# A change to a kernel

A Trainium2 kernel in raw Bass. Each change is traced through the code before it is run; then its result is given, and at the end why.

## The inputs

The reference program's inputs, by name, type and shape:

~~~text
x: float32 [12500, 48]
src: int32 [200000]
dst: int32 [200000]
edge_attr_32: float32 [200000, 32]
edge_attr_48: float32 [200000, 48]
L0_gnn_W1: float32 [128, 128]
L0_gnn_b1: float32 [128]
L0_gnn_W2: float32 [128, 48]
L0_gnn_b2: float32 [48]
L1_gnn_eps: float32 [1]
~~~

## The kernel

This version passes the check below. Parts that the changes do not touch are left out, as marked.

~~~python
from contextlib import ExitStack
import concourse.bass as bass
from concourse import mybir
F32 = mybir.dt.float32
I32 = mybir.dt.int32
U32 = mybir.dt.uint32
ALU = mybir.AluOpType
ACT = mybir.ActivationFunctionType
AX = mybir.AxisListType
N = 12500
D = 48
DE = 32
H = 128
E = 200000
P = 128
TILES = 4
# ... lines 17 to 39 stand in the diff
        def sb(name, shape, dt=F32):
            return ctx.enter_context(nc.sbuf_tensor(name, shape, dt))
        def pb(name, shape, dt=F32):
            return ctx.enter_context(nc.psum_tensor(name, shape, dt))
        def sem(name):
            return ctx.enter_context(nc.semaphore(name))
        def sems(name, n):
            return [sem(f"{name}{k}") for k in range(n)]
        x1_dram = nc.dram_tensor("x1_dram", (N, D), F32, kind="Internal").ap()
        table = [nc.dram_tensor(f"table{n}_dram", (TROWS, D), F32, kind="Internal").ap() for n in range(2)]
        ident_sb = sb("ident_sb", [P, P])
        iota_sb = sb("iota_sb", [P, WIN])
        center_sb = sb("center_sb", [D, D])
        w1_dst = sb("w1_dst", [D, H])
        w2_sb = sb("w2_sb", [H, D])
        b1_sb = sb("b1_sb", [H, 1])
        b2_sb = sb("b2_sb", [P, D])
# ... lines 57 to 72 stand in the diff
        x_win = sb("x_win", [D, UNROLL, WIN])
        w_edge = sb("w_edge", [P, UNROLL, H])
        edgeT = sb("edgeT", [P, 2, GE])
        hT = sb("hT", [H, 2, GE])
# ... lines 77 to 92 stand in the diff
        earlier_sb = sb("earlier_sb", [P, P])
        spare_sb = sb("spare_sb", [P, 1])
# ... lines 95 to 100 left out
        ps_t = [pb(f"ps_t{k}", [P, GE]) for k in range(2)]
        ps_h = [pb(f"ps_h{k}", [H, GE]) for k in range(2)]
# ... lines 103 to 113 stand in the diff
        s_wide = sem("s_wide")
        s_windows = sem("s_windows")
# ... lines 116 to 122 stand in the diff
        s_x = sem("s_x")
        s_x1 = sem("s_x1")
        s_out = sem("s_out")
        N_CONST = 14
# ... lines 127 to 133 stand in the diff
                      "msg", "row", "same", "merged", "addend", "added", "step")
            return {w: sem(f"g{n}_{w}") for w in counts}
        S0, S1 = layer_sems(0), layer_sems(1)
        G0, G1 = general_sems(0), general_sems(1)
        block = ctx.enter_context(nc.Block())
        def wait_group(eng, s, i, u, back=0):
            if isinstance(i, int) and UNROLL * i + u - back < 0:
                return
            eng.wait_ge(s, i * UNROLL + (u - back + 1))
        def wait_count(eng, s, h, per, n):
# ... lines 144 to 167 stand in the diff
                sp.dma_start(idx[:, slot:slot + 2, :].rearrange("p g t -> p (g t)"),
                             src_tiles[:, bass.ds(i * (UNROLL * TILES) + h * 2 * TILES, 2 * TILES)]).then_inc(done, 16)
            def load_e32(done, half, slot):
                sp.dma_start(edge[:, slot:slot + 2, :, 2 * D:P].rearrange("p g t f -> p (g t) f"),
                             e32[bass.ds(half, 1), :, :].rearrange("a p (t f) -> (a p) t f", f=DE)).then_inc(done, 16)
            def load_e48(done, half, slot):
                sp.dma_start(e48_sb[:, slot:slot + 2, :, :].rearrange("p g t f -> p (g t f)"),
                             e48[bass.ds(half, 1), :, :].rearrange("a p n -> (a p) n")).then_inc(done, 16)
            load_idx(S0["idx"][0], 0, 0, 0)
# ... lines 177 to 205 stand in the diff
                def loads(h):
                    wait_count(sp, G["added"], h, 32 * TILES, 0)
                    sp.dma_start(idx[:, 0:2, :].rearrange("p g t -> p (g t)"),
                                 src_tiles[:, bass.ds(h * 2 * TILES, 2 * TILES)]).then_inc(G["idx"], 16)
                    (load_e48 if n else load_e32)(G["edges"], h, 0)
# ... lines 211 to 230 stand in the diff
        def _(pool):
            def gather(cols, rows_of, index, done):
# ... lines 233 to 239 stand in the diff
                    for t in range(TILES):
# ... lines 241 to 250 stand in the diff
                        pool.wait_ge(G["idx"], h * 16 + 16)
                        wait_count(pool, G["dst"], h, 2, u + 1)
                        pool.sem_inc(s_passed, 1)
                        for t in range(TILES):
                            gather(edge[:, u, t, D:2 * D], x1_dram if n else x, idx[:, u, t:t + 1], G["rows"])
                            if n == 0:
                                gather(edge[:, u, t, 0:D], x, dst_idx[:, t:t + 1], G["rows"])
                        for t in range(TILES):
                            wait_count(pool, G["addend"], h, 2 * TILES, u * TILES + t + 1)
                            pool.sem_inc(s_passed, 1)
                            pool.indirect_dma_start(out=table[n], in_=addend[:, :], in_offset=None, compute_op=ALU.add,
                                                    out_offset=bass.IndirectOffsetOnAxis(ap=target[:, :], axis=0),
                                                    ).then_inc(G["added"], 16)
                pool.wait_ge(G["table"], 16)
                peeled(pool, steps, HALVES)
            def general():
                for u in range(UNROLL):
                    pool.wait_ge(S0["rows"][u], 16 * TILES)
                general_layer(G0, 0)
                pool.wait_ge(s_x1, 16 * CHUNKS)
                general_layer(G1, 1)
            by_width(pool, general, windowed)
# ... lines 273 to 278 stand in the diff
                act.dma_start(dst[:, :], src).then_inc(s_const, 16)
            for u in range(UNROLL):
# ... lines 281 to 321 stand in the diff
                    nc.scalar.activation(edgeT[:, 0, :], ps_t[0][:, :], ACT.Copy).then_inc(G0["edgeT"], 1)
                    wait_count(act, G0["pre"], h, 2, u + 1)
                    nc.scalar.activation(hT[:, 0, :], ps_h[0][:, :], ACT.Relu, bias=b1_sb[:, :]).then_inc(G0["h"], 1)
            def general_steps1(h):
                for u in range(2):
                    wait_count(act, G1["sum"], h, 2, u + 1)
# ... lines 328 to 346 stand in the diff
                wait_group(pe, S["acc"], i, u, back=back + 1)
                wait_group(pe, S["msg"], i, u, back=back)
                v = (u - back) % UNROLL
                for t in range(TILES):
                    last = nc.tensor.matmul(ps_s[:, :], lhsT=msg[:, v % 2, t, :], rhs=edge[:, v, t, 0:WIN],
                                            start=(t == 0), stop=(t == TILES - 1))
                last.then_inc(S["seg"], 1)
            def output_layer(i, u, back):
                v = (u - back) % UNROLL
                wait_group(pe, S0["msg"], i, u, back=back + 1)
                wait_group(pe, S0["h"], i, u, back=back)
                for t in range(TILES):
# ... lines 359 to 366 stand in the diff
                    wait_group(pe, S0["onehot"], i, u)
                    wait_group(pe, S0["edgeT"], i, u, back=2)
                    pe.wait_ge(S0["rows"][u], i * (16 * TILES) + 16 * TILES)
                    for t in range(TILES):
                        last = nc.tensor.transpose(ps_t[u % 2][:, t * P:(t + 1) * P], edge[:, u, t, :], ident_sb[:, :])
                    last.then_inc(S0["trans"], 1)
                    nc.tensor.matmul(ps_a[:, :], lhsT=x_win[:, u, :], rhs=w1_dst[:, :], start=True, stop=True).then_inc(S0["awin"], 1)
                    if not first_group(i, u):
                        output_layer(i, u, 1)
                    wait_group(pe, S0["stat"], i, u)
                    wait_group(pe, S0["h"], i, u, back=2)
                    wait_group(pe, S0["edgeT"], i, u)
# ... lines 379 to 406 stand in the diff
                    wait_count(pe, G["dst"], h, 2, u + 1)
                    wait_count(pe, G["same"], h, 2 * TILES, n)
                    nc.tensor.transpose(ps_row, dst_f[:, t:t + 1].to_broadcast([P, P]), ident_sb[:, :]).then_inc(G["row"], 1)
# ... lines 410 to 413 left out
            def general_steps0(h):
                for u in range(2):
                    pe.wait_ge(G0["edges"], h * 16 + 16)
                    wait_count(pe, G0["rows"], h, 64 * TILES, (u + 1) * 32 * TILES)
                    for t in range(TILES):
                        last = nc.tensor.transpose(ps_t[0][:, t * P:(t + 1) * P], edge[:, u, t, :], ident_sb[:, :])
                    last.then_inc(G0["trans"], 1)
                    wait_count(pe, G0["edgeT"], h, 2, u + 1)
                    nc.tensor.matmul(ps_h[0][:, :], lhsT=w_full[:, :], rhs=edgeT[:, 0, :], start=True, stop=True).then_inc(G0["pre"], 1)
                    wait_count(pe, G0["h"], h, 2, u + 1)
                    for t in range(TILES):
                        last = nc.tensor.matmul(ps_m[:, t, :], lhsT=hT[:, 0, t * P:(t + 1) * P], rhs=w2_sb[:, :], start=True, stop=True)
                    last.then_inc(G0["msgp"], 1)
# ... lines 427 to 430 left out
            def general():
                pe.wait_ge(s_known, 2)
# ... lines 433 to 436 left out
        def _(dve):
            def linked(s):
                count = [0]
                def link(ins):
                    count[0] += 1
                    ins.then_inc(s, 1)
                    dve.wait_ge(s, count[0])
                return link
# ... lines 445 to 471 stand in the diff
                wait_group(dve, S["seg"], i, u, back=UNROLL - ahead)
                for t in range(TILES):
                    last = nc.vector.tensor_scalar(edge[:, (u + ahead) % UNROLL, t, 0:WIN], iota_sb[:, :],
                                                   rel[:, bass.ds(i * UNROLL + u + ahead, 1), t], None, ALU.is_equal)
                last.then_inc(S["onehot"], 1)
            def accumulate(S, n, i, u, back):
                first = dve.value_load(base_row[0:1, bass.ds(i * UNROLL + (u - back), 1)], min_val=0, max_val=N - WIN)
                wait_group(dve, S["acc"], i, u, back=back + 1)
                wait_group(dve, S["seg"], i, u, back=back)
                nc.vector.tensor_tensor(acc[n][0:D, bass.ds(first, WIN)], acc[n][0:D, bass.ds(first, WIN)], ps_s[:, :], ALU.add).then_inc(S["acc"], 1)
            def add_b2(done, slot):
                nc.vector.tensor_tensor(msg[:, slot, :, :], ps_m[:, :, :], b2_sb[:, :].unsqueeze(1).to_broadcast([P, TILES, D]),
                                        ALU.add).then_inc(done, 1)
            def offset_messages(i, u, back):
# ... lines 486 to 545 stand in the diff
                    count = [0]
                    def step(ins):
                        count[0] += 1
                        ins.then_inc(G["step"], 1)
                        wait_count(dve, G["step"], h, per_half[0], count[0])
                    for u in range(2):
                        dst_of = dst_t[:, bass.ds(h * (2 * TILES) + u * TILES, TILES)]
                        if n == 0:
                            step(nc.vector.tensor_scalar(dst_idx[:, :], dst_of, 0.0, None, ALU.add))
                        nc.vector.tensor_scalar(dst_f[:, :], dst_of, 0.0, None, ALU.add).then_inc(G["dst"], 1)
# ... lines 556 to 558 left out
                        else:
                            dve.wait_ge(G["edges"], h * 16 + 16)
                            wait_count(dve, G["rows"], h, 32 * TILES, (u + 1) * 16 * TILES)
                            nc.vector.tensor_tensor(pre1[:, 0, :, :], edge[:, u, :, D:2 * D], e48_sb[:, u, :, :], ALU.add).then_inc(G["sum"], 1)
                        for t in range(TILES):
                            m = u * TILES + t
                            wait_count(dve, G["dst"], h, 2, u + 1)
# ... lines 566 to 568 left out
                            step(nc.vector.tensor_tensor(same_earlier[:, :], same[:, :], earlier_sb[:, :], ALU.mult))
                            step(nc.vector.tensor_reduce(n_earlier[:, :], same_earlier[:, :], AX.X, ALU.add))
                            step(nc.vector.tensor_tensor(to_spare[:, :], spare_sb[:, :], dst_f[:, t:t + 1], ALU.subtract))
                            step(nc.vector.scalar_tensor_tensor(to_spare[:, :], n_earlier[:, :], 0.0, to_spare[:, :], ALU.is_gt, ALU.mult))
                            wait_count(dve, G["added"], h, 32 * TILES, 16 * m)
                            step(nc.vector.tensor_tensor(target[:, :], to_spare[:, :], dst_f[:, t:t + 1], ALU.add))
                            wait_count(dve, G["merged"], h, 2 * TILES, m + 1)
# ... lines 576 to 593 stand in the diff
                dve.wait_ge(s_xT, 16)
                general_layer(G0, S0, 0, link)
                dve.wait_ge(s_x1, 16 * CHUNKS)
                general_layer(G1, S1, 1, link)
            by_width(dve, general, windowed)
def kernel(**inputs):
# ... lines 600 to 602 left out
    x, src, dst = (np.asarray(inputs[k]) for k in ("x", "src", "dst"))
    e32, e48 = np.asarray(inputs["edge_attr_32"]), np.asarray(inputs["edge_attr_48"])
    def padded_rows(a, rows, fill):
        out = np.full((rows,) + a.shape[1:], fill, a.dtype)
        out[:a.shape[0]] = a
        return out
    def by_halves(a):
        f = a.shape[1]
# ... lines 611 to 624 stand in the diff
        "w2": np.asarray(inputs["L0_gnn_W2"]),
        "b1": np.asarray(inputs["L0_gnn_b1"]).reshape(H, 1),
        "b2": np.asarray(inputs["L0_gnn_b2"]).reshape(1, D),
        "eps": np.asarray(inputs["L1_gnn_eps"]).reshape(1, 1),
# ... lines 629 to 634 stand in the diff
    nc = bacc.Bacc("TRN2", target_bir_lowering=False, num_devices=1)
    args = [nc.dram_tensor(k, a.shape, mybir.dt.from_np(a.dtype), kind="ExternalInput").ap() for k, a in arrays.items()]
    out = nc.dram_tensor("out", (N, D), F32, kind="ExternalOutput").ap()
    build(nc, *args, out)
    return run_bass_kernel_spmd(nc, [arrays], core_ids=[0]).results[0]["out"]
~~~

## The check

Each version is built for the chip and then run in the instruction-level simulator with its race detector on. The run must end, and the outputs must be finite and agree with the reference within bounds. A version can fail by a data race, a semaphore race, a deadlock, NaN or inf, wrong values, a read of memory that it has not written, or a refusal by the build. The simulator fills memory that was never written with NaN and refuses most reads of bytes that still belong to an earlier tile. The race detector takes semaphore waits and drains, with what follows from them, as order. Queue order serves between TensorE's matmuls and transposes, except in the row-tile case below; on another engine it does not order a compute instruction's write after an earlier compute instruction's read, whatever the distance. It also counts as data races, when nothing orders them, two engines on one PSUM bank and 32-partition quadrant, reads included; two matmuls from different row tiles of one tiling mode into one bank and quadrant; and two Pool instructions in which different Q7 cores both read or both write the same 16 partitions, the cores being counted from each operand's start partition. A wait on an engine's compute instruction covers its earlier compute instructions. Most reads of SBUF or PSUM bytes last written under another tensor's name are refused, padding included.

## Change 1, to the kernel above

~~~diff
--- before.py
+++ after.py
@@ -17,23 +17,25 @@
 GE = P * TILES
 UNROLL = 4
 WIN = 48
-GROUPS = -(-E // (GE * UNROLL)) * UNROLL
-ITERS = GROUPS // UNROLL
-EPAD = GROUPS * GE
-HALVES = GROUPS // 2
-GP = GROUPS // 4
-BLK = 100
-NP = N // BLK
+GROUPS = -(-E // GE)
+ITERS = -(-GROUPS // UNROLL)
+LAST = GROUPS - 1 - (ITERS - 1) * UNROLL
+SLOTS = ITERS * UNROLL
+EPAD = SLOTS * GE
+HALVES = SLOTS // 2
 CHUNKS = 10
-CB = BLK // CHUNKS
-NBANKS = 4
+CN = N // CHUNKS
+CB = 10
+NP = CN // CB
+EARLY = CHUNKS - 1
+NORM_ITER = ITERS - 1 - EARLY
 ACCW = P * ITERS
 XROWS = N + 1
 TROWS = -(-(XROWS + P) // P) * P
 NORM_EPS = 1e-5
-assert NP * BLK == N and ACCW >= N and GP <= P and CB * D <= GE and WIN + D + DE == P
-assert 4 * GE + GROUPS * TILES + TROWS // P * D <= ACCW
-def build(nc, x, xT, src_tiles, dst_tiles, dst_groups, e32, e48, w1, w2, b1, b2, eps, ident, iota, center,
+assert CHUNKS * NP * CB == N and NP <= P and ACCW >= N and ITERS <= P and CB * D <= GE and WIN + D + DE == P
+assert UNROLL * GE + SLOTS * TILES + TROWS // P * D <= ACCW
+def build(nc, x, xT, src_tiles, dst_tiles, dst_groups, e32, e48, w1, w2, b1, b2, eps, ident, iota, center, normed,
           earlier, spare, out):
     ctx = ExitStack()
     with ctx:
@@ -57,16 +59,18 @@
         res_scale = sb("res_scale", [P, 1])
         norm_eps = sb("norm_eps", [P, 1])
         zeros = sb("zeros", [D, P])
-        ones = sb("ones", [GP, P])
-        low = sb("low", [GP, 4])
-        high = sb("high", [GP, 4])
-        base = sb("base", [GP, 4])
-        wide = sb("wide", [GP, 4])
-        spread = sb("spread", [GP, GP, 4])
-        base_row = sb("base_row", [1, GROUPS], I32)
+        ones = sb("ones", [ITERS, P])
+        low = sb("low", [ITERS, UNROLL])
+        high = sb("high", [ITERS, UNROLL])
+        base = sb("base", [ITERS, UNROLL])
+        wide = sb("wide", [ITERS, UNROLL])
+        normed_sb = sb("normed_sb", [ITERS, 1])
+        late = sb("late", [ITERS, UNROLL])
+        spread = sb("spread", [ITERS, ITERS, UNROLL])
+        base_row = sb("base_row", [1, SLOTS], I32)
         n_wide = sb("n_wide", [1, 1])
         n_wide_i = sb("n_wide_i", [1, 1], I32)
-        rel = sb("rel", [P, GROUPS + 1, TILES])
+        rel = sb("rel", [P, SLOTS, TILES])
         idx = sb("idx", [P, UNROLL, TILES], U32)
         edge = sb("edge", [P, UNROLL, TILES, P])
         e48_sb = sb("e48_sb", [P, UNROLL, TILES, D])
@@ -77,16 +81,17 @@
         pre1 = sb("pre1", [P, 2, TILES, D])
         msg = sb("msg", [P, 2, TILES, D])
         acc = [sb("acc0", [D, ACCW]), sb("acc1", [P, ACCW])]
-        dst_g = acc[1][0:GP, 0:4 * GE].bitcast(I32)
-        dst_t = acc[1][:, 4 * GE:4 * GE + GROUPS * TILES].bitcast(I32)
-        zero_table = acc[1][:, 4 * GE + GROUPS * TILES:4 * GE + GROUPS * TILES + TROWS // P * D]
-        feats = sb("feats", [NP, BLK, D])
-        resid = sb("resid", [NP, BLK, D])
-        square = sb("square", [NP, 2, CB, D])
-        mean = sb("mean", [NP, BLK])
-        var = sb("var", [NP, BLK])
-        std = sb("std", [NP, BLK])
-        rstd = sb("rstd", [NP, BLK])
+        dst_g = acc[1][0:ITERS, 0:UNROLL * GE].bitcast(I32)
+        dst_t = acc[1][:, UNROLL * GE:UNROLL * GE + SLOTS * TILES].bitcast(I32)
+        zero_table = acc[1][:, UNROLL * GE + SLOTS * TILES:UNROLL * GE + SLOTS * TILES + TROWS // P * D]
+        staged = sb("staged", [D, CN])
+        feats = sb("feats", [NP, CHUNKS, CB * D])
+        resid = sb("resid", [NP, CHUNKS, CB * D])
+        square = sb("square", [NP, 2, CB * D])
+        mean = sb("mean", [NP, CHUNKS, CB])
+        var = sb("var", [NP, CHUNKS, CB])
+        std = sb("std", [NP, CHUNKS, CB])
+        rstd = sb("rstd", [NP, CHUNKS, CB])
         dst_idx = sb("dst_idx", [P, TILES], U32)
         dst_f = sb("dst_f", [P, TILES])
         w_full = sb("w_full", [P, H])
@@ -103,11 +108,12 @@
         ps_a = pb("ps_a", [WIN, H])
         ps_m = pb("ps_m", [P, TILES, D])
         ps_s = pb("ps_s", [D, WIN])
-        ps_nodes = [*ps_t, *ps_h]
+        ps_nodes = pb("ps_nodes", [P, GE])[0:NP, 0:CB * D]
         ps_row, ps_merged = ps_t[1][:, 0:P], ps_h[1][:, 0:D]
         s_dst_g = sem("s_dst_g")
         s_dst_t = sem("s_dst_t")
         s_ident = sem("s_ident")
+        s_normed = sem("s_normed")
         s_const = sem("s_const")
         s_set = sem("s_set")
         s_spread = sem("s_spread")
@@ -116,7 +122,6 @@
         s_n_wide = sem("s_n_wide")
         s_known = sem("s_known")
         s_prologue = sem("s_prologue")
-        s_narrow = sem("s_narrow")
         s_general = sem("s_general")
         s_passed = sem("s_passed")
         s_xT = sem("s_xT")
@@ -127,7 +132,7 @@
         def layer_sems(n):
             per_slot = {"idx": 2, "edges": 2, "window": UNROLL, "rows": UNROLL}
             counts = ("onehot", "awin", "stat", "trans", "edgeT", "pre", "h", "msgp", "sum", "msg", "seg", "acc",
-                      "nodes", "resid", "square", "var", "std", "norm")
+                      "staged", "nodes", "resid", "square", "var", "std", "rstd", "norm")
             return {**{w: sems(f"s{n}_{w}", k) for w, k in per_slot.items()}, **{w: sem(f"s{n}_{w}") for w in counts}}
         def general_sems(n):
             counts = ("zeroed", "table", "idx", "edges", "dst", "rows", "trans", "edgeT", "pre", "h", "msgp", "sum",
@@ -144,24 +149,41 @@
             if isinstance(h, int) and per * h + n <= 0:
                 return
             eng.wait_ge(s, h * per + n)
-        def peeled(eng, body, count=ITERS):
+        def peeled(eng, body, count):
             body(0)
             with eng.Fori(1, count) as i:
                 body(i)
+        def layer(eng, body):
+            body(0, None)
+            with eng.Fori(1, NORM_ITER) as i:
+                body(i, None)
+            with eng.Fori(NORM_ITER, ITERS - 1) as i:
+                body(i, i - NORM_ITER)
+            body(ITERS - 1, None)
+        def groups_of(i):
+            return range(LAST + 1 if isinstance(i, int) and i == ITERS - 1 else UNROLL)
+        def first_iteration(i):
+            return isinstance(i, int) and i == 0
         def first_group(i, u):
-            return isinstance(i, int) and i == 0 and u == 0
+            return first_iteration(i) and u == 0
+        def last_group(i, u):
+            return isinstance(i, int) and i == ITERS - 1 and u == LAST
         def by_width(eng, general, windowed):
             eng.wait_ge(s_known, 2)
-            wide_groups = eng.value_load(n_wide_i[0:1, 0:1], min_val=0, max_val=GROUPS)
+            wide_groups = eng.value_load(n_wide_i[0:1, 0:1], min_val=0, max_val=SLOTS)
             with eng.If(wide_groups > 0):
                 general()
             with eng.Else():
                 windowed()
-        def store_nodes(sp, S, dram, done):
-            nodes = dram.rearrange("(p k) f -> p k f", p=NP)
-            for c in range(CHUNKS):
-                sp.wait_ge(S["norm"], c + 1)
-                sp.dma_start(nodes[:, c * CB:(c + 1) * CB, :], feats[:, c * CB:(c + 1) * CB, :]).then_inc(done, 16)
+        def one(t, c):
+            return t[:, bass.ds(c, 1)]
+        def by_chunk(sums):
+            return sums[0:D, 0:N].rearrange("d (c n) -> d c n", c=CHUNKS)
+        def by_node(dram):
+            return dram.rearrange("(c p k) f -> p c (k f)", c=CHUNKS, p=NP)
+        def store_chunk(sp, S, dram, done, c):
+            sp.wait_ge(S["norm"], c + 1)
+            sp.dma_start(one(by_node(dram), c), one(feats, c)).then_inc(done, 16)
         @block.sync
         def _(sp):
             def load_idx(done, i, h, slot):
@@ -177,29 +199,39 @@
             sp.dma_start(dst_g, dst_groups).then_inc(s_dst_g, 16)
             load_idx(S0["idx"][1], 0, 1, 2)
             sp.dma_start(dst_t, dst_tiles).then_inc(s_dst_t, 16)
-            def loads0(i):
-                for u in range(UNROLL):
+            def loads0(i, c):
+                for u in groups_of(i):
                     if u % 2 == 0:
                         wait_group(sp, S0["trans"], i, u + 1, back=UNROLL)
-                        if not isinstance(i, int):
+                        if not first_iteration(i):
                             load_idx(S0["idx"][u // 2], i, u // 2, u)
                         load_e32(S0["edges"][u // 2], i * 2 + u // 2, u)
                     wait_group(sp, S0["awin"], i, u, back=UNROLL)
                     first = sp.value_load(base_row[0:1, bass.ds(i * UNROLL + u, 1)], min_val=0, max_val=N - WIN)
                     sp.dma_start(x_win[:, u, :], xT[:, bass.ds(first, WIN)]).then_inc(S0["window"][u], 16)
-            def loads1(i):
+                if c is not None:
+                    store_chunk(sp, S0, x1_dram, s_x1, c)
+            def loads1(i, c):
                 for h in range(2):
                     wait_group(sp, S1["sum"], i, 2 * h + 1, back=UNROLL)
                     load_idx(S1["idx"][h], i, h, 2 * h)
                     load_e48(S1["edges"][h], i * 2 + h, 2 * h)
+                if c is not None:
+                    store_chunk(sp, S1, out, s_out, c)
+            def loads_and_stores(loads):
+                with sp.Fori(1, NORM_ITER + 1) as i:
+                    loads(i, None)
+                with sp.Fori(NORM_ITER + 1, ITERS - 1) as i:
+                    loads(i, i - (NORM_ITER + 1))
+                loads(ITERS - 1, EARLY - 1)
             def windowed():
-                peeled(sp, loads0)
+                loads0(0, None)
+                loads_and_stores(loads0)
                 sp.wait_ge(S0["trans"], GROUPS)
-                loads1(0)
-                store_nodes(sp, S0, x1_dram, s_x1)
-                with sp.Fori(1, ITERS) as i:
-                    loads1(i)
-                store_nodes(sp, S1, out, s_out)
+                loads1(0, None)
+                store_chunk(sp, S0, x1_dram, s_x1, EARLY)
+                loads_and_stores(loads1)
+                store_chunk(sp, S1, out, s_out, EARLY)
                 sp.wait_ge(s_x1, 16 * CHUNKS)
                 sp.wait_ge(s_out, 16 * CHUNKS)
             def general_layer(G, n):
@@ -211,20 +243,20 @@
                 sp.wait_ge(G["zeroed"], 1)
                 sp.dma_start(table[n].rearrange("(p r) f -> p (r f)", p=P), zero_table).then_inc(G["table"], 16)
                 peeled(sp, loads, HALVES)
-                sp.wait_ge(G["added"], 16 * TILES * GROUPS)
+                sp.wait_ge(G["added"], 16 * TILES * SLOTS)
                 sp.wait_ge(G["table"], 16)
-                sp.dma_start(resid[:, :, :].rearrange("p k f -> p (k f)"),
-                             table[n][0:N, :].rearrange("(p k) f -> p (k f)", p=NP)).then_inc(G["table"], 16)
+                sp.dma_start(resid[:, :, :], by_node(table[n][0:N, :])).then_inc(G["table"], 16)
             def general():
                 for u in range(UNROLL):
                     sp.wait_ge(S0["rows"][u], 16 * TILES)
-                sp.dma_start(feats[:, :, :].rearrange("p k f -> p (k f)"),
-                             x[0:N, :].rearrange("(p k) f -> p (k f)", p=NP)).then_inc(s_x, 16)
+                sp.dma_start(feats[:, :, :], by_node(x[0:N, :])).then_inc(s_x, 16)
                 general_layer(G0, 0)
-                store_nodes(sp, S0, x1_dram, s_x1)
+                for c in range(CHUNKS):
+                    store_chunk(sp, S0, x1_dram, s_x1, c)
                 sp.wait_ge(s_x1, 16 * CHUNKS)
                 general_layer(G1, 1)
-                store_nodes(sp, S1, out, s_out)
+                for c in range(CHUNKS):
+                    store_chunk(sp, S1, out, s_out, c)
                 sp.wait_ge(s_out, 16 * CHUNKS)
             by_width(sp, general, windowed)
         @block.gpsimd
@@ -233,7 +265,7 @@
                 pool.indirect_dma_start(out=cols, out_offset=None, in_=rows_of,
                                         in_offset=bass.IndirectOffsetOnAxis(ap=index, axis=0)).then_inc(done, 16)
             def gathers(S, rows_of, read, i):
-                for u in range(UNROLL):
+                for u in groups_of(i):
                     pool.wait_ge(S["idx"][u // 2], i * 16 + 16)
                     wait_group(pool, S[read], i, u, back=UNROLL)
                     pool.sem_inc(s_passed, 1)
@@ -241,10 +273,14 @@
                         gather(edge[:, u, t, D:2 * D], rows_of, idx[:, u, t:t + 1], S["rows"][u])
             gathers(S0, x, "trans", 0)
             def windowed():
-                with pool.Fori(1, ITERS) as i:
-                    gathers(S0, x, "trans", i)
+                def others(S, rows_of, read):
+                    with pool.Fori(1, ITERS - 1) as i:
+                        gathers(S, rows_of, read, i)
+                    gathers(S, rows_of, read, ITERS - 1)
+                others(S0, x, "trans")
                 pool.wait_ge(s_x1, 16 * CHUNKS)
-                peeled(pool, lambda i: gathers(S1, x1_dram, "sum", i))
+                gathers(S1, x1_dram, "sum", 0)
+                others(S1, x1_dram, "sum")
             def general_layer(G, n):
                 def steps(h):
                     for u in range(2):
@@ -273,6 +309,7 @@
         @block.scalar
         def _(act):
             act.dma_start(ident_sb[:, :], ident).then_inc(s_ident, 16)
+            act.dma_start(normed_sb[:, :], normed).then_inc(s_normed, 16)
             for dst, src in ((iota_sb, iota), (w1_dst, w1[0:D, :]), (w2_sb, w2), (b1_sb, b1),
                              (b2_sb, b2.to_broadcast([P, D])), (res_scale, eps.to_broadcast([P, 1])),
                              (center_sb, center), (w_full, w1), (earlier_sb, earlier), (spare_sb, spare)):
@@ -281,41 +318,55 @@
                 act.dma_start(w_edge[D:P, u, :], w1[D:P, :]).then_inc(s_const, 16)
             act.dma_start(acc[0][:, 0:N], xT).then_inc(s_xT, 16)
             act.wait_ge(s_const, 16 * N_CONST)
-            def steps0(i):
-                for u in range(UNROLL):
+            def squares(S, slot, centred):
+                nc.scalar.activation(square[:, slot:slot + 1, :], centred, ACT.Square).then_inc(S["square"], 1)
+            def deviations(S, c):
+                act.wait_ge(S["var"], c + 1)
+                nc.scalar.activation(one(std, c), one(var, c), ACT.Sqrt, bias=norm_eps[0:NP, :], scale=1.0 / D).then_inc(S["std"], 1)
+            def squares_of_sums(n, S, c):
+                act.wait_ge(S["resid" if n else "nodes"], c + 1)
+                squares(S, 0, one(resid, c) if n else ps_nodes.unsqueeze(1))
+            def norm_steps_before(n, S, c, u):
+                if c is not None and u == 2:
+                    squares_of_sums(n, S, c)
+                if c is not None and u == 3:
+                    deviations(S, c)
+            def norm_steps_after(n, S, i, c, u):
+                if c is not None and u == 0:
+                    act.wait_ge(S["acc"], i * UNROLL)
+                    nc.scalar.activation(staged[:, :].unsqueeze(1), by_chunk(acc[n])[:, bass.ds(c, 1), :],
+                                         ACT.Copy).then_inc(S["staged"], 1)
+            def steps0(i, c):
+                for u in groups_of(i):
+                    norm_steps_before(0, S0, c, u)
                     wait_group(act, S0["pre"], i, u, back=2)
                     wait_group(act, S0["trans"], i, u)
                     nc.scalar.activation(edgeT[:, u % 2, :], ps_t[u % 2][:, :], ACT.Copy).then_inc(S0["edgeT"], 1)
                     wait_group(act, S0["msgp"], i, u, back=2)
                     wait_group(act, S0["pre"], i, u)
                     nc.scalar.activation(hT[:, u % 2, :], ps_h[u % 2][:, :], ACT.Relu, bias=b1_sb[:, :]).then_inc(S0["h"], 1)
-            def steps1(i):
-                for u in range(UNROLL):
+                    norm_steps_after(0, S0, i, c, u)
+            def steps1(i, c):
+                for u in groups_of(i):
+                    norm_steps_before(1, S1, c, u)
                     wait_group(act, S1["seg"], i, u, back=2)
                     wait_group(act, S1["sum"], i, u)
                     nc.scalar.activation(msg[:, u % 2, :, :], pre1[:, u % 2, :, :], ACT.Relu).then_inc(S1["msg"], 1)
-            def norm(S, in_psum):
+                    norm_steps_after(1, S1, i, c, u)
+            def windowed():
+                for n, S, steps in ((0, S0, steps0), (1, S1, steps1)):
+                    layer(act, steps)
+                    squares_of_sums(n, S, EARLY)
+                    deviations(S, EARLY)
+            def norm(S):
                 for c in range(CHUNKS + 1):
                     if c < CHUNKS:
                         if c >= 2:
                             act.wait_ge(S["var"], c - 1)
-                        if in_psum:
-                            act.wait_ge(S["nodes"], c + 1)
-                            centred = ps_nodes[c % NBANKS][0:NP, 0:CB * D].rearrange("p (k f) -> p k f", f=D)
-                        else:
-                            act.wait_ge(S["resid"], c + 1)
-                            centred = resid[:, c * CB:(c + 1) * CB, :]
-                        nc.scalar.activation(square[:, c % 2, :, :], centred, ACT.Square).then_inc(S["square"], 1)
+                        act.wait_ge(S["resid"], c + 1)
+                        squares(S, c % 2, one(resid, c))
                     if c >= 1:
-                        b = c - 1
-                        act.wait_ge(S["var"], b + 1)
-                        nc.scalar.activation(std[:, b * CB:(b + 1) * CB], var[:, b * CB:(b + 1) * CB], ACT.Sqrt,
-                                             bias=norm_eps[0:NP, :], scale=1.0 / D).then_inc(S["std"], 1)
-            def windowed():
-                peeled(act, steps0)
-                norm(S0, in_psum=True)
-                peeled(act, steps1)
-                norm(S1, in_psum=False)
+                        deviations(S, c - 1)
             def general_steps0(h):
                 for u in range(2):
                     wait_count(act, G0["trans"], h, 2, u + 1)
@@ -328,19 +379,19 @@
                     nc.scalar.activation(msg[:, 0, :, :], pre1[:, 0, :, :], ACT.Relu).then_inc(G1["msg"], 1)
             def general():
                 peeled(act, general_steps0, HALVES)
-                norm(S0, in_psum=False)
+                norm(S0)
                 peeled(act, general_steps1, HALVES)
-                norm(S1, in_psum=False)
+                norm(S1)
             act.wait_ge(s_set, 1)
             by_width(act, general, windowed)
         @block.tensor
         def _(pe):
             pe.wait_ge(s_set, 1)
             pe.wait_ge(s_spread, 1)
-            nc.tensor.matmul(ps_t[0][:, 0:GROUPS], lhsT=ones[:, :], rhs=spread[:, :, :].rearrange("p q c -> p (q c)"),
+            nc.tensor.matmul(ps_t[0][:, 0:SLOTS], lhsT=ones[:, :], rhs=spread[:, :, :].rearrange("p q c -> p (q c)"),
                              start=True, stop=True).then_inc(s_windows, 1)
             pe.wait_ge(s_wide, 1)
-            nc.tensor.matmul(ps_t[1][:, 0:4], lhsT=ones[:, :], rhs=wide[:, :], start=True, stop=True).then_inc(s_n_wide, 1)
+            nc.tensor.matmul(ps_t[1][:, 0:UNROLL], lhsT=ones[:, :], rhs=wide[:, :], start=True, stop=True).then_inc(s_n_wide, 1)
             pe.wait_ge(s_ident, 16)
             pe.wait_ge(s_const, 16 * N_CONST)
             def sum_messages(S, i, u, back):
@@ -359,8 +410,8 @@
                     last = nc.tensor.matmul(ps_m[:, t, :], lhsT=hT[:, v % 2, t * P:(t + 1) * P], rhs=w2_sb[:, :],
                                             start=True, stop=True)
                 last.then_inc(S0["msgp"], 1)
-            def steps0(i):
-                for u in range(UNROLL):
+            def steps0(i, c):
+                for u in groups_of(i):
                     pe.wait_ge(S0["window"][u], i * 16 + 16)
                     wait_group(pe, S0["stat"], i, u, back=1)
                     pe.wait_ge(S0["edges"][u // 2], i * 16 + 16)
@@ -379,28 +430,31 @@
                     nc.tensor.matmul(ps_h[u % 2][:, :], lhsT=w_edge[:, u, :], rhs=edgeT[:, u % 2, :], start=True, stop=True).then_inc(S0["pre"], 1)
                     if not first_group(i, u):
                         sum_messages(S0, i, u, 1)
-            def steps1(i):
-                for u in range(UNROLL):
+                    if c is not None and u == 1:
+                        pe.wait_ge(S0["staged"], c + 1)
+                        to_nodes(S0, staged[:, :])
+            def steps1(i, c):
+                for u in groups_of(i):
                     wait_group(pe, S1["onehot"], i, u)
                     sum_messages(S1, i, u, 0)
-            def to_nodes(S, n, freed):
+                    if c is not None and u == 1:
+                        pe.wait_ge(S1["staged"], c + 1)
+                        to_nodes(S1, staged[:, :])
+            def to_nodes(S, sums):
+                for k in range(CB):
+                    last = nc.tensor.matmul(ps_nodes[:, k * D:(k + 1) * D], lhsT=sums[:, k:k + (NP - 1) * CB + 1:CB],
+                                            rhs=center_sb[:, :], start=True, stop=True)
+                last.then_inc(S["nodes"], 1)
+            def last_to_nodes(S, n):
                 pe.wait_ge(S["acc"], GROUPS)
-                for c in range(CHUNKS):
-                    if c >= NBANKS:
-                        pe.wait_ge(S[freed], c - NBANKS + 1)
-                    for k in range(CB):
-                        first = c * CB + k
-                        last = nc.tensor.matmul(ps_nodes[c % NBANKS][0:NP, k * D:(k + 1) * D],
-                                                lhsT=acc[n][0:D, first:first + (NP - 1) * BLK + 1:BLK],
-                                                rhs=center_sb[:, :], start=True, stop=True)
-                    last.then_inc(S["nodes"], 1)
+                to_nodes(S, acc[n][0:D, EARLY * CN:N])
             def windowed():
-                peeled(pe, steps0)
-                output_layer(ITERS, 0, 1)
-                sum_messages(S0, ITERS, 0, 1)
-                to_nodes(S0, 0, "norm")
-                peeled(pe, steps1)
-                to_nodes(S1, 1, "resid")
+                layer(pe, steps0)
+                output_layer(ITERS - 1, LAST + 1, 1)
+                sum_messages(S0, ITERS - 1, LAST + 1, 1)
+                last_to_nodes(S0, 0)
+                layer(pe, steps1)
+                last_to_nodes(S1, 1)
             def merge_tiles(G, h, u):
                 for t in range(TILES):
                     n = u * TILES + t
@@ -445,27 +499,28 @@
             link = linked(s_prologue)
             nc.vector.memset(zeros[:, :], 0.0)
             nc.vector.memset(norm_eps[:, :], NORM_EPS)
-            nc.vector.memset(rel[:, GROUPS:GROUPS + 1, :], -1.0)
             link(nc.vector.memset(ones[:, :], 1.0))
             dve.sem_inc(s_set, 1)
             dve.wait_ge(s_dst_g, 16)
-            by_group = dst_g.rearrange("p (g e) -> p g e", g=4)
+            by_group = dst_g.rearrange("p (g e) -> p g e", g=UNROLL)
             link(nc.vector.tensor_reduce(low[:, :], by_group, AX.X, ALU.min))
             link(nc.vector.tensor_scalar(base[:, :], low[:, :], float(N - WIN), None, ALU.min))
             dve.wait_ge(s_ident, 16)
-            nc.vector.tensor_tensor(spread[:, :, :], ident_sb[0:GP, 0:GP].unsqueeze(2).to_broadcast([GP, GP, 4]),
-                                    base[:, :].unsqueeze(1).to_broadcast([GP, GP, 4]), ALU.mult).then_inc(s_spread, 1)
+            nc.vector.tensor_tensor(spread[:, :, :], ident_sb[0:ITERS, 0:ITERS].unsqueeze(2).to_broadcast([ITERS, ITERS, UNROLL]),
+                                    base[:, :].unsqueeze(1).to_broadcast([ITERS, ITERS, UNROLL]), ALU.mult).then_inc(s_spread, 1)
+            dve.wait_ge(s_normed, 16)
+            nc.vector.tensor_scalar(late[:, :], base[:, :], normed_sb[:, :], None, ALU.is_lt)
             link(nc.vector.tensor_reduce(high[:, :], by_group, AX.X, ALU.max))
             link(nc.vector.tensor_tensor(high[:, :], high[:, :], base[:, :], ALU.subtract))
-            nc.vector.tensor_scalar(wide[:, :], high[:, :], float(WIN), None, ALU.is_ge).then_inc(s_wide, 1)
+            nc.vector.scalar_tensor_tensor(wide[:, :], high[:, :], float(WIN), late[:, :], ALU.is_ge, ALU.max).then_inc(s_wide, 1)
             dve.wait_ge(s_windows, 1)
-            nc.vector.tensor_copy(base_row[:, :], ps_t[0][0:1, 0:GROUPS]).then_inc(s_known, 1)
+            nc.vector.tensor_copy(base_row[:, :], ps_t[0][0:1, 0:SLOTS]).then_inc(s_known, 1)
             dve.wait_ge(s_n_wide, 1)
-            link(nc.vector.tensor_reduce(n_wide[:, :], ps_t[1][0:1, 0:4], AX.X, ALU.add))
+            link(nc.vector.tensor_reduce(n_wide[:, :], ps_t[1][0:1, 0:UNROLL], AX.X, ALU.add))
             nc.vector.tensor_copy(n_wide_i[:, :], n_wide[:, :]).then_inc(s_known, 1)
             dve.wait_ge(s_dst_t, 16)
-            link(nc.vector.tensor_tensor(rel[:, 0:GROUPS, :], dst_t.rearrange("p (g t) -> p g t", t=TILES),
-                                         ps_t[0][:, 0:GROUPS].unsqueeze(2).to_broadcast([P, GROUPS, TILES]), ALU.subtract))
+            link(nc.vector.tensor_tensor(rel[:, :, :], dst_t.rearrange("p (g t) -> p g t", t=TILES),
+                                         ps_t[0][:, 0:SLOTS].unsqueeze(2).to_broadcast([P, SLOTS, TILES]), ALU.subtract))
             dve.wait_ge(s_const, 16 * N_CONST)
             link(nc.vector.tensor_scalar(res_scale[:, :], res_scale[:, :], 2.0, None, ALU.add))
             def onehot(S, i, u, ahead=0):
@@ -486,60 +541,72 @@
                 wait_group(dve, S0["seg"], i, u, back=back + 2)
                 wait_group(dve, S0["msgp"], i, u, back=back)
                 add_b2(S0["msg"], (u - back) % 2)
-            def steps0(i):
+            def steps0(i, c):
                 nc.vector.tensor_copy(acc[1][0:D, bass.ds(i * P, P)], zeros[:, :])
-                for u in range(UNROLL):
+                for u in groups_of(i):
                     wait_group(dve, S0["pre"], i, u, back=UNROLL)
                     wait_group(dve, S0["awin"], i, u)
                     nc.vector.tensor_copy(w_edge[0:WIN, u, :], ps_a[:, :]).then_inc(S0["stat"], 1)
-                    onehot(S0, i, u, ahead=1)
+                    if not last_group(i, u):
+                        onehot(S0, i, u, ahead=1)
                     if not first_group(i, u):
                         offset_messages(i, u, 1)
                         accumulate(S0, 0, i, u, 1)
-            def steps1(i):
-                for u in range(UNROLL):
-                    onehot(S1, i, u, ahead=1)
+                    norm_steps(S0, c, u, in_psum)
+            def steps1(i, c):
+                for u in groups_of(i):
+                    if not last_group(i, u):
+                        onehot(S1, i, u, ahead=1)
+                    if c is not None and u == 2:
+                        add_residual(S1, c)
                     wait_group(dve, S1["msg"], i, u, back=2)
                     dve.wait_ge(S1["edges"][u // 2], i * 16 + 16)
                     dve.wait_ge(S1["rows"][u], i * (16 * TILES) + 16 * TILES)
                     nc.vector.tensor_tensor(pre1[:, u % 2, :, :], edge[:, u, :, D:2 * D], e48_sb[:, u, :, :], ALU.add).then_inc(S1["sum"], 1)
                     if not first_group(i, u):
                         accumulate(S1, 1, i, u, 1)
-            def chunk(t, c):
-                return t[:, c * CB:(c + 1) * CB]
+                    norm_steps(S1, c, u, in_resid)
+            def as_nodes(t):
+                return t.rearrange("p c (k f) -> p (c k) f", f=D)
+            def flat(t):
+                return t.rearrange("p c k -> p (c k)")
             def over_features(t):
-                return t.unsqueeze(2).to_broadcast([NP, CB, D])
-            def norm(S, link, center, in_psum):
-                for c in range(CHUNKS + 1):
-                    if c < CHUNKS:
-                        center(c)
-                        dve.wait_ge(S["square"], c + 1)
-                        nc.vector.tensor_reduce(chunk(var, c), square[:, c % 2, :, :], AX.X, ALU.add).then_inc(S["var"], 1)
-                    if c >= 1:
-                        b = c - 1
-                        centred = (ps_nodes[b % NBANKS][0:NP, 0:CB * D].rearrange("p (k f) -> p k f", f=D) if in_psum
-                                   else resid[:, b * CB:(b + 1) * CB, :])
-                        dve.wait_ge(S["std"], b + 1)
-                        link(nc.vector.reciprocal(chunk(rstd, b), chunk(std, b)))
-                        nc.vector.tensor_tensor(feats[:, b * CB:(b + 1) * CB, :], centred, over_features(chunk(rstd, b)), ALU.mult).then_inc(S["norm"], 1)
+                return flat(t).unsqueeze(2).to_broadcast([NP, CB, D])
+            def add_residual(S, c):
+                dve.wait_ge(S["nodes"], c + 1)
+                nc.vector.scalar_tensor_tensor(one(resid, c), one(feats, c), res_scale[0:NP, :], ps_nodes.unsqueeze(1),
+                                               ALU.mult, ALU.add).then_inc(S["resid"], 1)
+            def sum_squares(S, c, slot):
+                dve.wait_ge(S["square"], c + 1)
+                nc.vector.tensor_reduce(flat(one(var, c)), as_nodes(square[:, slot:slot + 1, :]), AX.X, ALU.add).then_inc(S["var"], 1)
+            def divide(S, c, centred):
+                dve.wait_ge(S["std"], c + 1)
+                nc.vector.reciprocal(one(rstd, c), one(std, c)).then_inc(S["rstd"], 1)
+                dve.wait_ge(S["rstd"], c + 1)
+                nc.vector.tensor_tensor(as_nodes(one(feats, c)), centred, over_features(one(rstd, c)), ALU.mult).then_inc(S["norm"], 1)
+            def in_psum(c):
+                return ps_nodes.rearrange("p (k f) -> p k f", f=D)
+            def in_resid(c):
+                return as_nodes(one(resid, c))
+            def norm_steps(S, c, u, centred):
+                if c is not None and u == 2:
+                    sum_squares(S, c, 0)
+                if c is not None and u == 3:
+                    divide(S, c, centred(c))
             def windowed():
-                link = linked(s_narrow)
-                def center1(c):
-                    dve.wait_ge(S1["nodes"], c + 1)
-                    summed = ps_nodes[c % NBANKS][0:NP, 0:CB * D].rearrange("p (k f) -> p k f", f=D)
-                    nc.vector.scalar_tensor_tensor(resid[:, c * CB:(c + 1) * CB, :], feats[:, c * CB:(c + 1) * CB, :],
-                                                   res_scale[0:NP, :], summed, ALU.mult, ALU.add).then_inc(S1["resid"], 1)
                 onehot(S0, 0, 0)
                 dve.wait_ge(s_xT, 16)
-                peeled(dve, steps0)
-                offset_messages(ITERS, 0, 1)
-                accumulate(S0, 0, ITERS, 0, 1)
+                layer(dve, steps0)
+                offset_messages(ITERS - 1, LAST + 1, 1)
+                accumulate(S0, 0, ITERS - 1, LAST + 1, 1)
                 onehot(S1, 0, 0)
-                norm(S0, link, lambda c: None, in_psum=True)
-                peeled(dve, steps1)
-                accumulate(S1, 1, ITERS, 0, 1)
-                dve.wait_ge(s_x1, 16 * CHUNKS)
-                norm(S1, link, center1, in_psum=False)
+                sum_squares(S0, EARLY, 0)
+                divide(S0, EARLY, in_psum(EARLY))
+                layer(dve, steps1)
+                accumulate(S1, 1, ITERS - 1, LAST + 1, 1)
+                add_residual(S1, EARLY)
+                sum_squares(S1, EARLY, 0)
+                divide(S1, EARLY, in_resid(EARLY))
             def general_layer(G, S, n, link):
                 per_half = [0]
                 def steps(h):
@@ -576,18 +643,23 @@
                             nc.vector.tensor_copy(addend[:, :], ps_merged).then_inc(G["addend"], 1)
                     per_half[0] = count[0]
                 def center(c):
-                    r, f = resid[:, c * CB:(c + 1) * CB, :], feats[:, c * CB:(c + 1) * CB, :]
+                    r, f, m = one(resid, c), one(feats, c), one(mean, c)
                     if n == 0:
                         link(nc.vector.tensor_tensor(r, r, f, ALU.add))
                     else:
                         link(nc.vector.scalar_tensor_tensor(r, f, res_scale[0:NP, :], r, ALU.mult, ALU.add))
-                    link(nc.vector.tensor_reduce(chunk(mean, c), r, AX.X, ALU.add))
-                    link(nc.vector.tensor_scalar(chunk(mean, c), chunk(mean, c), 1.0 / D, None, ALU.mult))
-                    nc.vector.tensor_tensor(r, r, over_features(chunk(mean, c)), ALU.subtract).then_inc(S["resid"], 1)
+                    link(nc.vector.tensor_reduce(flat(m), as_nodes(r), AX.X, ALU.add))
+                    link(nc.vector.tensor_scalar(m, m, 1.0 / D, None, ALU.mult))
+                    nc.vector.tensor_tensor(as_nodes(r), as_nodes(r), over_features(m), ALU.subtract).then_inc(S["resid"], 1)
                 nc.vector.memset(zero_table, 0.0).then_inc(G["zeroed"], 1)
                 peeled(dve, steps, HALVES)
                 dve.wait_ge(G["table"], 32)
-                norm(S, link, center, in_psum=False)
+                for c in range(CHUNKS + 1):
+                    if c < CHUNKS:
+                        center(c)
+                        sum_squares(S, c, c % 2)
+                    if c >= 1:
+                        divide(S, c - 1, in_resid(c - 1))
             def general():
                 link = linked(s_general)
                 dve.wait_ge(s_x, 16)
@@ -611,14 +683,14 @@
         a = padded_rows(a, EPAD, 0).reshape(HALVES, 2, P, TILES * f)
         return np.ascontiguousarray(a.transpose(0, 2, 1, 3)).reshape(HALVES, P, 2 * TILES * f)
     def by_tiles(a, fill):
-        a = padded_rows(a, EPAD, fill).reshape(GROUPS, P, TILES)
-        return np.ascontiguousarray(a.transpose(1, 0, 2)).reshape(P, GROUPS * TILES)
+        a = padded_rows(a, EPAD, fill).reshape(SLOTS, P, TILES)
+        return np.ascontiguousarray(a.transpose(1, 0, 2)).reshape(P, SLOTS * TILES)
     arrays = {
         "x": padded_rows(x, XROWS, 0),
         "xT": np.ascontiguousarray(x.T),
         "src_tiles": by_tiles(src, 0).view(np.uint32),
         "dst_tiles": by_tiles(dst, N),
-        "dst_groups": padded_rows(dst, EPAD, dst[-1]).reshape(GP, 4 * GE),
+        "dst_groups": padded_rows(dst, EPAD, dst[-1]).reshape(ITERS, UNROLL * GE),
         "e32": by_halves(e32),
         "e48": by_halves(e48),
         "w1": np.asarray(inputs["L0_gnn_W1"]),
@@ -629,6 +701,7 @@
         "ident": np.eye(P, dtype=np.float32),
         "iota": np.tile(np.arange(WIN, dtype=np.float32), (P, 1)),
         "center": (np.eye(D) - 1.0 / D).astype(np.float32),
+        "normed": (np.clip(np.arange(ITERS) - NORM_ITER + 1, 0, EARLY) * np.float32(CN)).astype(np.float32).reshape(ITERS, 1),
         "earlier": np.tril(np.ones((P, P), np.float32), -1),
         "spare": (N + 1 + np.arange(P, dtype=np.float32)).reshape(P, 1),
     }
~~~

### Trace

1. Hunks in order.
- Constants: GROUPS=391, ITERS=98, LAST=2, SLOTS=392, EPAD=200704, HALVES=196, CN=1250, CB=10, NP=125, EARLY=9, NORM_ITER=88; asserts.
- Buffers: `normed_sb`, `late`, `staged` are new; `rel` loses one row; `feats`, `resid`, `square`, `mean`, `var`, `std`, `rstd` are reshaped.
- PSUM: `ps_nodes` gets its own tensor. Semaphores: `s_normed`, `staged`, `rstd` new, `s_narrow` gone.
- Helpers: `layer`, `groups_of`, `one`, `by_chunk`, `by_node`, `store_chunk`.
- Sync and Pool: stores run inside the loops, and the last iteration has three groups.
- ACT, PE, DVE: chunks 0 to 8 are normalised inside iterations 88 to 96 and chunk 9 afterwards; the prologue adds the `late` test; the general path uses the new layout.
- Host: `SLOTS` reshapes, `normed`.

2. Constants. 390*512=199680, so GROUPS=391; LAST=390-388=2. 10*125*10=12500, ACCW=12544, and 2048+1568+4752=8368 fits. The old rounded GROUPS was 392, equal to SLOTS, so HALVES and the 98-row prologue are unchanged. The asserts hold.

3. Space. `staged` adds 5000 B per partition. The large items are acc 100352, feats and resid 38400, edge 8192, edgeT and hT 8192, rel 6272; with the printed rest the total is near 190 KB against about 208 KiB usable. In PSUM, `ps_t` and `ps_h` take four banks. The printed code copies `ps_a` on DVE while PE may write `ps_m`, which would conflict in one bank, so `ps_a` and `ps_m` must each have a bank, and `ps_s` likely has its own too. `ps_nodes` is the eighth of eight; the Trainium skill's PSUM page gives eight. It fits.

4. Prologue. `late` reads linked `base` and `normed_sb`, after `dve.wait_ge(s_normed, 16)`. It carries no increment; is it complete when `wide` is computed? The following `link(... high ...)` instructions wait on later DVE instructions, and such a wait covers earlier ones. `normed[88]=1250` and `normed[96]=11250`, so in the windowed path every group of iteration 88+c has base at least 1250*(c+1). With sorted, evenly spread dst, iteration 88 starts near node 11264 and iteration 96 near 12288, so nothing is late. `rel` needs no padding row: `last_group` skips the ahead call, and the largest index is 390.

5. Last iteration, i=97, u=0..2. Sync waits `trans` at 386 and 388, then loads idx and e32 halves 194 and 195. `first_iteration(97)` is false, so idx is loaded. Pool and PE wait for `idx[1]` and `edges[1]` at u=2, covering the unused slot 3. `trans` totals 97*4+3=391, meeting `wait_ge(S0["trans"], GROUPS)`. The tail uses (97, 3, back=1): v=2, h at 391, msg at 390, and `sum_messages` waits acc 390 and msg 391. DVE waits msgp 391, uses slot 0, then base_row 390. hT slot 0 and msg slot 0 match group 390. Closed.

6. Staging. ACT waits `S["acc"], i * UNROLL`, at i=88 the value 352, then copies columns 0..1249 of acc. Can DVE write them meanwhile? Groups 352 and later have base at least 1250 by step 4, so the bytes are disjoint. The zeroing of `acc[1]` is on DVE in layer 0, earlier than the S1 acc increments ACT waits for. Is `staged` overwritten for c+1 while PE reads chunk c? In layer 0 ACT has waited `nodes` c+1 at u=2; in layer 1 it waits `resid`, whose producer waited `nodes`. Closed.

7. `to_nodes`: `k:k+(NP-1)*CB+1:CB` for k=9 ends at element 1249 and yields 125 columns; node p*10+k agrees with `(c p k) f -> p c (k f)`. Ten outputs of 48 columns make 480 fp32, inside a bank. Each `start=True` clears written bits, not data, and nothing accumulates, so the earlier columns survive (PSUM page).

8. `ps_nodes` reuse and bank conflicts. Layer 0: ACT squares it at u=2, DVE divides from it at u=3 after `std`; square, var and std order the two readers. PE writes chunk c+1 after `staged` c+2, which ACT produces after acc reaches 4(i+1). DVE makes that increment after its u=3 divide, and ACT squared earlier. For chunk 9 PE waits acc 391, after DVE's `square` wait and divide of chunk 8. Layer 1: only DVE reads the bank, in `add_residual`, again before the next acc threshold. Closed.

9. Deadlock in layer 0, i=88. ACT u=0 finishes hT, then needs acc 352: DVE's u=0 accumulate of group 351 needs PE's u=0 seg, which follows pre(88,0) and needs only edgeT already issued. PE's u=1 gives `nodes` 1 without ACT u=2. ACT squares, then evacuates u=2; PE's u=2 seg lets DVE reach `sum_squares`; var 1 releases ACT's u=3 deviations, then edgeT(88,3); DVE's u=3 divide finds std. No cycle.

10. Deadlock in layer 1. DVE u=2 waits `nodes` before `pre1`(i,2). PE u=1 needs msg(i,1), from sum(i,1) issued by DVE at u=1, and acc 4i+1, also done at DVE u=1. ACT waits `resid` before msg(i,2); DVE supplies it, accumulates group 4i+1, then waits `square`, which ACT has issued before msg(i,2). ACT's msg(i,2) precedes its var wait at u=3, so DVE's u=3 accumulate completes. No cycle.

11. Removed wait: `dve.wait_ge(s_x1, 16 * CHUNKS)` in windowed. It ordered feats against the x1 stores and DVE's own earlier writes. Does anything replace it? Pool waits `s_x1` at 160 before `gathers(S1, ...)`; DVE waits `S1["rows"][u]` in iteration 0, long before chunk 0. The stores waited `norm`, so layer 0's feats writes, rstd reads and store reads are all behind. The feats read in `add_residual` and its rewrite in `divide` are linked by resid, ACT, square. The rstd self-read is guarded by `S["rstd"]`.

12. Stores. Sync's loop from 89 to 96 stores chunks 0 to 7 and `loads(97, 8)` stores chunk 8, each after `norm` c+1 from the preceding compute iteration and after this iteration's loads. Chunk 9 follows `loads1(0, None)`, which needs no x1. Ten stores give 160. Intermediate DMA counts are not waited on. `square` slot 0 is rewritten only after ACT's var wait.

13. Crossing layers: `onehot(S1, 0, 0)` rewrites slot 0 after seg 391; PE's first S1 `ps_s` write follows its acc 391 wait; ACT's first S1 msg write follows nodes 10, which PE produces after its last msg read. Closed.

14. Operands and general path. `add_residual` has one PSUM input. `as_nodes` merges a size-1 dim with ten 48-element rows: [125,10,48]; `flat` gives [125,10]. Offsets with `bass.ds(c, 1)` stay at chunks 0 to 8. In the general path DVE's order center(c), sum_squares(c), divide(c-1) matches ACT's square(c), deviations(c-1), and `resid` and `feats` share `by_node`. `SLOTS` keeps the added count at 25088. Some general lines are left out; the printed ones agree.

15. Weighing. No fault was found. The riskiest access is ACT reading a chunk of acc while DVE accumulates; `ALU.is_lt` on `normed_sb`, with the acc wait, closes it. The removed s_x1 wait is covered by `rows`. Remaining doubt lies in the builder's treatment of dynamic chunk operands. The forecast is a pass.

Verdict before the run: it passes the check (chance of passing: 82 in 100).

### Result

The version passed the check.

## Why change 1 passed

A near version deadlocked:

~~~text
DeadlockException: Deadlock detected!
simulate(): machine quiescent with 23 timeline(s) still parked — deadlock:
  core 0 I-1182: parked on SemWait { wait: SyncWait { sync_type: semaphore, id: 118, ant_name: Some("s0_idx0"), wait_mode: sem_ge_imm, wait_value: Some(1568), wait_reg: None }, receive_overhead_ns: 8 }
  core 0 I-1719: parked on SemWait { wait: SyncWait { sync_type: semaphore, id: 133, ant_name: Some("s0_trans"), wait_mode: sem_ge_imm, wait_value: Some(389), wait_reg: None }, receive_overhead_ns: 8 }
[cut]
~~~

From that version to this one:

~~~diff
--- before.py
+++ after.py
@@ -163,6 +163,8 @@
         def groups_of(i):
             return range(LAST + 1 if isinstance(i, int) and i == ITERS - 1 else UNROLL)
+        def first_iteration(i):
+            return isinstance(i, int) and i == 0
         def first_group(i, u):
-            return isinstance(i, int) and i == 0 and u == 0
+            return first_iteration(i) and u == 0
         def last_group(i, u):
             return isinstance(i, int) and i == ITERS - 1 and u == LAST
@@ -202,5 +204,5 @@
                     if u % 2 == 0:
                         wait_group(sp, S0["trans"], i, u + 1, back=UNROLL)
-                        if not isinstance(i, int):
+                        if not first_iteration(i):
                             load_idx(S0["idx"][u // 2], i, u // 2, u)
                         load_e32(S0["edges"][u // 2], i * 2 + u // 2, u)
~~~

In this version the last iteration runs as a Python call, `body(ITERS - 1, None)` and `loads(ITERS - 1, EARLY - 1)`, so `i` is an int there as well as in the first. Only iteration 0 has its indices loaded beforehand, by `load_idx(S0["idx"][0], 0, 0, 0)` and its twin. `if not first_iteration(i):` skips the load there and nowhere else.

The near version tested `if not isinstance(i, int):`, which also skipped iteration 97. `s0_idx0` then got increments from iterations 0 to 96 only: 97*16 = 1552. `pool.wait_ge(S["idx"][u // 2], i * 16 + 16)` asks 97*16+16 = 1568 at u=0, the first parked value. Until that wait is met Pool issues no gathers for iteration 97, PE cannot transpose group 388 (it waits on `rows`), and `trans` stays at 388. The second parked wait, 389, is `wait_group(act, S0["trans"], i, u)` at i=97, u=0: likely ACT, since the message names no engine. The rule comes from the code: every waited count needs its increments. `loads1` has no such test and was not at risk.

The other risk, ACT copying finished columns of `acc` while DVE adds to others, is held off by `ALU.is_lt` on `normed_sb`, which sends a late window to the general path, and by the wait for `i * UNROLL`.

On a chip. No chip run of this version is shown, and a pass in the simulator leaves that open.

The trace in hindsight. The forecast was right. Step 5 decided it: "`first_iteration(97)` is false, so idx is loaded" is the line the near version lacked; step 15 ranks the `acc` read above it.

Step 9 is false in "needs only edgeT already issued": `sum_messages` at i=88, u=0 also waits `msg` 352 and `acc` 351, and `output_layer` waits `h` 352 and `msg` 351. All come from earlier work or from DVE's `offset_messages`, so there is still no cycle.

Step 3's bank count and space total rest on unprinted lines and on an inference about bank placement; the pass settles both for the build. Step 4's node figures assume evenly spread dst. Step 14's "stay at chunks 0 to 8" is false as written: the calls with `EARLY` and the general path also pass chunk 9, which is still inside the ten chunks. The pass also settles the doubt about dynamic chunk operands.

To carry over. When a loop's last iteration is peeled into a Python call, check each `isinstance(i, int)` test that used to mean "first iteration", and recount the increments against the waits of that last iteration.
